# A change to a kernel

A Trainium2 kernel in raw Bass. Each change is traced through the code before it is run; then its result is given, and at the end why.

## The inputs

The reference program's inputs, by name, type and shape:

~~~text
L0_attn_resid: float32 [2, 1024, 128]
L0_attn_norm_w: float32 [128]
L0_attn_skip_w: float32 [256, 128]
L0_attn_in_w: float32 [256, 128]
L0_attn_conv_w: float32 [256, 1, 4]
L0_attn_conv_b: float32 [256]
L0_attn_Wd1: float32 [64, 256]
L0_attn_Wd2_w: float32 [256, 64]
L0_attn_Wd2_b: float32 [256]
L0_attn_WB: float32 [16, 256]
L0_attn_WC: float32 [16, 256]
L0_attn_A_log: float32 [256, 16]
L0_attn_W_D: float32 [256]
L0_attn_out_w: float32 [128, 256]
L0_ffn_Wqkv: float32 [6, 128, 3072]
L0_ffn_q_scale: float32 [6, 64]
L0_ffn_k_scale: float32 [6, 64]
L0_ffn_Wo: float32 [6, 1024, 128]
L0_ffn_ln_g: float32 [6, 128]
L0_ffn_ln_b: float32 [6, 128]
L0_ffn_W1: float32 [6, 128, 682]
L0_ffn_b1: float32 [6, 682]
L0_ffn_W2: float32 [6, 341, 128]
L0_ffn_b2: float32 [6, 128]
L0_c: float32 [2, 128]
L0_wmod: float32 [128, 768]
~~~

## The kernel

This version passes the check below. Parts that the changes do not touch are left out, as marked.

~~~python
from contextlib import ExitStack
import numpy as np
import concourse.bass as bass
from concourse import mybir
F32 = mybir.dt.float32
BF16 = mybir.dt.bfloat16
ALU = mybir.AluOpType
ACT = mybir.ActivationFunctionType
AX = mybir.AxisListType
P = 128
B, L, D = 2, 1024, 128
T = B * L
TILES = T // P
CH = 512
NCH = T // CH
E, N, DDELTA, DCONV = 256, 16, 64, 4
HALVES = E // P
EPS = 1e-5
DEPTH, HEADS, DH, WIN = 6, 16, 64, 32
INNER = HEADS * DH
PAIRS = HEADS // 2
STEP = 256
PHASE = PAIRS * L // STEP
NSTEPS = PHASE * B * 6
# ... lines 25 to 28 left out
PAD = WIN
# ... lines 30 to 32 left out
def wait(eng, sem, value):
    if isinstance(value, int) and value <= 0:
        return
    eng.wait_ge(sem, value)
def load_set(nc, act, k):
    act.add_instruction(mybir.InstLoadActFuncSet(name=nc.get_next_instruction_name(), act_func_set_id=k))
def bcast_last(ap, n):
    return ap.unsqueeze(len(ap.shape)).to_broadcast(list(ap.shape) + [n])
def mamba_block(nc, d, keep):
    with ExitStack() as ctx:
# ... lines 43 to 46 left out
        XT, XRES, XS, MOD, ident, ones, epsc = (keep[k] for k in ("XT", "XRES", "XS", "MOD", "ident", "ones", "epsc"))
        W, QKS, QK4, TC, TS, MASKB, identb = (keep[k] for k in ("W", "QKS", "QK4", "TC", "TS", "MASKB", "identb"))
        ps = keep["ps"]
# ... lines 50 to 52 left out
        XC = sb("XC", [P, HALVES, T])
# ... lines 54 to 65 left out
        cols = sb("cols", [P, HALVES, 3])
# ... lines 67 to 73 left out
        HC = [scr[:, 8, :], scr[:, 9, :]]
        AEP = ps[:, 0:2, :].rearrange("p a b -> p (a b)")
        B_rows = nc.dram_tensor("B_rows", (N, T), F32).ap()
# ... lines 77 to 116 left out
        def _(sp):
# ... lines 118 to 121 left out
            for dst, src in ((norm_w[:], d["norm_w"]), (w_in[:], d["in_wT"]), (w_tap[:], d["conv_rows"]),
                             (w_skip[:], d["skip_wT"])):
                sp.dma_start(dst, src).then_inc(ld_in, 16)
            for dst, src in ((cols[:], d["cols"]), (w_cat[:], d["w_cat"]), (w_d2[:], d["Wd2T"]),
                             (a_log[:], d["A_log"]), (w_out[:], d["out_wT"])):
                sp.dma_start(dst, src).then_inc(ld_w, 16)
            sp.dma_start(QKS[:], d["qks"]).then_inc(ld_qks, 16)
            sp.dma_start(MASK, d["mask"]).then_inc(ld_mask, 16)
            def fetch(b, n, k):
                src = B_rows[bass.ds(n, 1), b * L:(b + 1) * L].to_broadcast([P, L])
                sp.dma_start(BQ[k], src).then_inc(b_in[k], 16)
# ... lines 133 to 144 left out
            for t in range(3):
                sp.dma_start(W[:, :, t, :], d["Wqkv"][0, :, t * INNER:(t + 1) * INNER]
# ... lines 147 to 167 left out
        def _(pe):
            def turn(c):
                pe.wait_ge(ld_x[c], 16)
                wait(pe, s_xt, c - 1)
                for k in range(CH // P):
                    mm = nc.tensor.transpose(ps[:, c % 2, k * P:(k + 1) * P], x_in[:, c * 4 + k, :], ident[:])
                mm.then_inc(s_xtp, 1)
# ... lines 175 to 186 left out
            def conv(c, h, bank):
                pe.wait_ge(xn, c + 1)
                for tap in range(DCONV):
                    mm = nc.tensor.matmul(ps[:, bank, :], w_tap[:, tap, h * P:(h + 1) * P], xn_cols(c, tap),
                                          start=(tap == 0), stop=(tap == DCONV - 1))
                mm.then_inc(conv_ps, 1)
# ... lines 193 to 195 left out
            def cat(c, bank):
                pe.wait_ge(xc, 2 * c + 2)
                for h in range(HALVES):
                    mm = nc.tensor.matmul(ps[0:DDELTA + 2 * N, bank, :], w_cat[:, h, :], chunk(XC[:, h, :], c),
                                          start=(h == 0), stop=(h == HALVES - 1))
                mm.then_inc(cat_ps, 1)
# ... lines 202 to 213 left out
            for j in range(6):
                mm = nc.tensor.matmul(ps[:, 7, j * B:(j + 1) * B], w_mod[:, j * D:(j + 1) * D], cT[:],
                                      start=True, stop=True)
            mm.then_inc(s_mod, 1)
# ... lines 218 to 269 left out
            def spread(b, n):
                wait(pe, hc, (b * N + n) * HALVES)
                row = ident[DDELTA:DDELTA + 2 * N, DDELTA + N + n:DDELTA + N + n + 1].to_broadcast([2 * N, P])
                for k in range(2):
                    mm = nc.tensor.matmul(ps[:, 2 + k, :], row,
                                          MID[DDELTA:DDELTA + 2 * N, b * L + k * CH:b * L + (k + 1) * CH],
                                          start=True, stop=True)
                mm.then_inc(c_ps, 1)
            def state(b, n, h, first=False, last=False):
# ... lines 279 to 281 left out
                for k in range(2):
                    mm = nc.tensor.matmul(ps[:, 4 + 2 * h + k, :], ident[:], HC[h][:, k * CH:(k + 1) * CH],
                                          start=first, stop=last, skip_group_check=True)
                mm.then_inc(yacc, 1)
# ... lines 286 to 301 left out
            def out(c):
                pe.wait_ge(y_g, max(4, 2 * c + 2))
                for h in range(HALVES):
                    mm = nc.tensor.matmul(ps[:, c, :], w_out[:, h, :], chunk(XC[:, h, :], c),
                                          start=(h == 0), stop=(h == HALVES - 1))
                mm.then_inc(o_ps, 1)
# ... lines 308 to 328 left out
        def _(act):
            def turned(c):
                act.wait_ge(s_xtp, c + 1)
                nc.scalar.copy(chunk(XT, c), ps[:, c % 2, :]).then_inc(s_xt, 1)
# ... lines 333 to 335 left out
            def inverse(c):
# ... lines 337 to 339 left out
                nc.scalar.activation(RST[:, c, :], RST[:, c, :], ACT.Exp, scale=-0.5).then_inc(rstd, 1)
# ... lines 341 to 343 left out
            def level(c):
# ... lines 345 to 347 left out
                nc.scalar.activation(RMS[:, c, :], RMS[:, c, :], ACT.Exp, scale=-0.5).then_inc(r_rstd, 1)
            def silu(c, h, bank):
                act.wait_ge(conv_ps, 2 * c + h + 1)
                nc.scalar.activation(chunk(XC[:, h, :], c), ps[:, bank, :], ACT.Silu,
                                     bias=cols[:, h, 0:1]).then_inc(xc, 1)
# ... lines 353 to 355 left out
            def middle(c, bank):
                act.wait_ge(cat_ps, c + 1)
                nc.scalar.copy(chunk(MID, c), ps[0:DDELTA + 2 * N, bank, :]).then_inc(mid, 1)
            def soft(c, banks):
                for h in range(HALVES):
                    n = 2 * c + h
                    act.wait_ge(dl_ps, n + 1)
                    nc.scalar.activation(SOFT[:, n, :], ps[:, banks[h], :], ACT.Abs,
                                         bias=cols[:, h, 1:2]).then_inc(sp_abs, 1)
                act.wait_ge(sp_abs, 2 * c + 2)
                both = SOFT[:, 2 * c:2 * c + 2, :]
                nc.scalar.activation(both, both, ACT.Exp, scale=-1.0).then_inc(sp_exp, 1)
# ... lines 368 to 388 left out
            nc.scalar.activation(a_neg[:], a_log[:], ACT.Exp).then_inc(s_aexp, 1)
# ... lines 390 to 417 left out
            def decay(b, n, h):
                t = (b * N + n) * HALVES + h
                wait(act, scan, t)
                nc.scalar.activation(AEP, DL[:, h, b * L:(b + 1) * L], ACT.Exp,
                                     scale=a_neg[:, h, bass.ds(n, 1)]).then_inc(ae, 1)
# ... lines 423 to 433 left out
            def inverse2(c):
# ... lines 435 to 437 left out
                nc.scalar.activation(RST[:, c, :], RST[:, c, :], ACT.Exp, scale=-0.5).then_inc(rstd2, 1)
            def upper(c):
                act.wait_ge(z2, c + 1)
                nc.scalar.activation(XS[0:D // 2, c // 2, PAD + (c % 2) * CH:PAD + (c % 2 + 1) * CH],
                                     CEN[0:D // 2, c, :], ACT.Identity, bias=MOD[0:D // 2, 3, c // 2:c // 2 + 1],
                                     scale=MOD[0:D // 2, 4, c // 2:c // 2 + 1]).then_inc(xs_ready, 1)
# ... lines 444 to 456 left out
        def _(dve):
# ... lines 458 to 460 left out
            def scaled(c):
                dve.wait_ge(rstd, c + 1)
                dve.wait_ge(sq, c + 1)
                nc.vector.tensor_tensor(CEN[:, c, :], CEN[:, c, :], RST[:, c, :], ALU.mult).then_inc(z, 1)
            def normed(c):
                dve.wait_ge(r_rstd, c + 1)
                dve.wait_ge(hh, c + 1)
                nc.vector.tensor_tensor(xn_cols(c), chunk(H1, c), RMS[:, c, :], ALU.mult).then_inc(xn, 1)
# ... lines 469 to 482 left out
            for i, j in enumerate((2, 5)):
                nc.vector.tensor_scalar(gtmp[:, i, 0, :], MOD[:, j, :], 0.0, 2.0, ALU.is_ge, ALU.mult).then_inc(s_modf, 1)
                nc.vector.scalar_tensor_tensor(gtmp[:, i, 1, :], MOD[:, j, :], -1.0, MOD[:, j, :],
                                               ALU.mult, ALU.max).then_inc(s_modf, 1)
# ... lines 487 to 489 left out
            for i, j in enumerate((2, 5)):
                nc.vector.scalar_tensor_tensor(MOD[:, j, :], gtmp[:, i, 0, :], -1.0, gtmp[:, i, 1, :],
                                               ALU.add, ALU.mult).then_inc(s_modf, 1)
            dve.wait_ge(s_aexp, 1)
            nc.vector.tensor_scalar(a_neg[:], a_neg[:], -1.0, None, ALU.mult).then_inc(s_aneg, 1)
            def relu(c, banks):
                for h in range(HALVES):
                    n = 2 * c + h
                    dve.wait_ge(sp_abs, n + 1)
                    nc.vector.tensor_scalar(chunk(DL[:, h, :], c), ps[:, banks[h], :], cols[:, h, 1:2], 0.0,
# ... lines 500 to 516 left out
            def do_scan(b, n, h):
# ... lines 518 to 521 left out
                nc.vector.tensor_tensor_scan(HS[h], AEP, DU[h], 0.0, ALU.mult, ALU.add).then_inc(scan, 1)
            def do_hc(b, n, h):
# ... lines 524 to 527 left out
                nc.vector.tensor_tensor(HC[h], HS[h], ps[:, 2:4, :].rearrange("p a b -> p (a b)"),
                                        ALU.mult).then_inc(hc, 1)
            for b in range(B):
# ... lines 531 to 542 left out
                for h in range(HALVES):
                    dve.wait_ge(yacc, (b + 1) * N * HALVES - 1 + h)
                    v = XC[:, h, b * L:(b + 1) * L]
                    nc.vector.scalar_tensor_tensor(v, v, cols[:, h, 2:3],
                                                   ps[:, 4 + 2 * h:6 + 2 * h, :].rearrange("p a b -> p (a b)"),
                                                   ALU.mult, ALU.add).then_inc(y_d, 1)
            def residual(c):
# ... lines 550 to 552 left out
                nc.vector.scalar_tensor_tensor(chunk(XRES, c), chunk(H1, c), modcol(2, c // 2), chunk(XT, c),
                                               ALU.mult, ALU.add).then_inc(x_new, 1)
# ... lines 555 to 560 left out
            def scaled2(c):
                dve.wait_ge(rstd2, c + 1)
                dve.wait_ge(sq2, c + 1)
                nc.vector.tensor_tensor(CEN[:, c, :], CEN[:, c, :], RST[:, c, :], ALU.mult).then_inc(z2, 1)
# ... lines 565 to 578 left out
        def _(pool):
            nc.gpsimd.memset(ident[:], 0.0).then_inc(s_id0, 1)
            pool.wait_ge(s_id0, 1)
            nc.gpsimd.affine_select(out=ident[:], in_=ident[:], compare_op=ALU.not_equal, fill=1.0, base=0,
# ... lines 583 to 586 left out
            nc.gpsimd.memset(XS[:, :, 0:PAD + 1], 0.0).then_inc(s_pads, 1)
            pool.wait_ge(ld_in, 64)
            nc.gpsimd.tensor_scalar(w_in[:], w_in[:], norm_w[:, 0:1], None, ALU.mult).then_inc(s_fold, 1)
            nc.gpsimd.tensor_scalar(w_skip[:], w_skip[:], norm_w[:, 0:1], None, ALU.mult).then_inc(s_taps, 1)
            pool.wait_ge(s_fold, 1)
            pool.wait_ge(s_pads, 2)
            nc.gpsimd.tensor_tensor(w_tap[:], w_tap[:], w_in[:].unsqueeze(1).to_broadcast([P, DCONV, E]),
                                    ALU.mult).then_inc(s_taps, 1)
            pool.wait_ge(s_modf, 2)
            for c in range(NCH):
                pool.wait_ge(z, c + 1)
                nc.gpsimd.tensor_scalar(chunk(H1, c), CEN[:, c, :], modcol(1, c // 2), modcol(0, c // 2),
                                        ALU.mult, ALU.add).then_inc(hh, 1)
            pool.wait_ge(ld_mask, 16)
            pool.wait_ge(s_id, 1)
            nc.gpsimd.tensor_copy(MASKB[:].rearrange("p f h c -> p (f h c)"), MASK).then_inc(s_half, 1)
            nc.gpsimd.tensor_copy(identb[:], ident[:])
# ... lines 604 to 606 left out
            def drives(c, h):
# ... lines 608 to 611 left out
                nc.gpsimd.tensor_tensor(u, DL[:, h, c * CH:(c + 1) * CH], XC[:, h, c * CH:(c + 1) * CH],
                                        ALU.mult).then_inc(u_done, 1)
            def scale_table(k):
# ... lines 615 to 618 left out
                nc.gpsimd.tensor_tensor(piece, piece, QK4[:].rearrange("p x h d -> p (x h d)"), ALU.mult).then_inc(tabs, 1)
            def drive(b, m, k, h):
# ... lines 621 to 624 left out
                nc.gpsimd.tensor_tensor(DU[h], U[:, h, b * L:(b + 1) * L], BQ[k], ALU.mult).then_inc(du, 1)
            def gate(c, h):
# ... lines 627 to 629 left out
                nc.gpsimd.tensor_tensor(v, v, chunk(SK[:, h, :], c), ALU.mult).then_inc(y_g, 1)
# ... lines 631 to 659 left out
            for c in range(NCH):
                pool.wait_ge(z2, c + 1)
                lo = PAD + 1 + (c % 2) * CH
                nc.gpsimd.tensor_scalar(XS[D // 2:D, c // 2, lo:lo + CH], CEN[D // 2:D, c, :],
                                        MOD[D // 2:D, 4, c // 2:c // 2 + 1], MOD[D // 2:D, 3, c // 2:c // 2 + 1],
                                        ALU.mult, ALU.add).then_inc(xs_ready, 1)
def transformer_block(nc, d, keep):
    with ExitStack() as ctx:
# ... lines 668 to 671 left out
        XT, XRES, XS, MOD, ident, ones, epsc = (keep[k] for k in ("XT", "XRES", "XS", "MOD", "ident", "ones", "epsc"))
        W, QKS, QK4, MASKB, identb = (keep[k] for k in ("W", "QKS", "QK4", "MASKB", "identb"))
        ps = keep["ps"]
        WO = sb("WO", [P, PAIRS, D])
# ... lines 676 to 678 left out
        TC = keep["TC"] + [sb("TC1", [P, L // P, 2 * P])]
        TS = keep["TS"] + [sb("TS1", [P, L // P, 2 * P])]
        lnb = sb("lnb", [P, 1])
        LEAST = sb("LEAST", [P, 8])
        QKT = sb("QKT", [P, 2, PAD + L])
        V = sb("V", [P, 16, 4, DH + 1])
        OT = sb("OT", [P, 2, PAIRS, CH])
        CEN = sb("CEN", [P, 2, CH])
        DEV = sb("DEV", [P, 2, CH])
        HID = sb("HID", [P, 2, 3, CH])
        SQ = sb("SQ", [P, 2, 8, DH])
        PC = sb("PC", [P, 2, 8, DH])
        PS = sb("PS", [P, 2, 8, DH])
        QK = sb("QK", [P, 2, 8, DH])
# ... lines 693 to 695 left out
        PR = sb("PR", [P, 2, 2, P])
        PT = sb("PT", [P, 2, 2, P])
        RC = sb("RC", [P, 2, 4])
        ON = sb("ON", [P, 2, 4, DH])
        OUT = OT[:].rearrange("p c k m -> p (c k m)")[:, 0:T].rearrange("p (n m) -> p n m", m=D)
# ... lines 701 to 705 left out
        (qk_ps, v_ps, sq, v_cp, ss, ssm, lns, rn, prods, rot, qk, qkT_ps, qkT, s_ps, mn, pr, pT_ps, pT, o_ps,
         rc, on, oT_ps, oT) = (sem("a_" + k) for k in (
             "qk_ps", "v_ps", "sq", "v_cp", "ss", "ssm", "lns", "rn", "prods", "rot", "qk", "qkT_ps", "qkT", "s_ps",
             "mn", "pr", "pT_ps", "pT", "o_ps", "rc", "on", "oT_ps", "oT"))
# ... lines 710 to 721 left out
        def x_cols(b, c):
            return XS[:, b, PAD + c * CH:PAD + (c + 1) * CH]
        def x_halves(b, c):
            lo = PAD + c * CH
# ... lines 726 to 730 left out
        def _(sp):
            def load_pair(l, i):
                sp.dma_start(W[:, i, :, :], qkv_dram[l, :, i]).then_inc(w_pair[i], 16)
# ... lines 734 to 736 left out
            def load_w1(l):
                sp.dma_start(W1[:], d["W1"][l]).then_inc(w_1, 16)
            def load_w2(l):
                sp.dma_start(W2[:, 0:2, :], d["W2"][l, 0:256, :].rearrange("(k p) m -> p k m", p=P)).then_inc(w_2, 16)
                sp.dma_start(W2[0:DI - 256, 2, :], d["W2"][l, 256:DI, :]).then_inc(w_2, 16)
            load_tables(1)
            sp.wait_ge(s_vz, 1)
            sp.dma_start(VEC[:, 0:3, :], d["vec3"]).then_inc(ld_vec, 16)
            for part in range(2):
                for m, (lo_, size) in enumerate(MT):
                    sp.dma_start(VEC[0:size, 3 + 3 * part + m, :],
                                 d["b1T"][part * DI + lo_:part * DI + lo_ + size, :]).then_inc(ld_vec, 16)
            sp.dma_start(WO[:], wo_dram[0]).then_inc(w_o, 16)
            load_w1(0)
            load_w2(0)
            sp.wait_ge(s_ones, 2)
            sp.wait_ge(s_v0, 1)
            for n in range(NSTEPS + PHASE):
                u, t = n % PHASE, n // PHASE - 1
                if n < NSTEPS:
                    b, l, i, s, par = place(n)
                    sp.wait_ge(v_cp, n + 1)
                    if n >= 4:
                        sp.wait_ge(v_sh[n % 4], 32 * (n // 4))
                    k0 = 2 * (n % 8)
                    k1 = k0 + 1 if s == 0 else k0
                    sp.dma_start(V[WIN:P, k0:k0 + 2, 2:4, :], V[0:P - WIN, k0:k0 + 2, 0:2, :]).then_inc(v_sh[n % 4], 16)
                    sp.dma_start(V[0:WIN, k1:k0 + 2, 2:4, :], V[P - WIN:P, k1 - 1:k0 + 1, 0:2, :]).then_inc(v_sh[n % 4], 16)
                    if b == 1 and s == 3 and l + 1 < DEPTH:
                        sp.wait_ge(v_ps, n + 1)
                        wait(sp, w_pair[i], 16 * l)
                        load_pair(l + 1, i)
                    if u == 2 and b == 0 and 1 <= l < DEPTH - 1:
                        sp.wait_ge(prods, n - 2)
                        wait(sp, w_tab[(l + 1) % 2], 32 * ((l + 2) // 2 - 1))
                        load_tables(l + 1)
                if t >= 1 and t % 2 == 1 and t < 2 * DEPTH - 1:
                    l = t // 2 + 1
                    if u == U_WO[1] + 1:
                        sp.wait_ge(wo_ps, 2 * t + 2)
                        sp.wait_ge(w_o, 16 * l)
                        sp.dma_start(WO[:], wo_dram[l]).then_inc(w_o, 16)
                    if u == U_FFN + 1:
                        sp.wait_ge(up_ps, 6 * t + 6)
                        sp.wait_ge(w_1, 16 * l)
                        load_w1(l)
                        sp.wait_ge(w2_ps, 2 * t + 2)
                        sp.wait_ge(w_2, 32 * l)
                        load_w2(l)
            for c in range(NCH):
                sp.wait_ge(fcp, c + 1)
                sp.dma_start(d["out"][:, 4 * c:4 * c + 4, :], OUT[:, 4 * c:4 * c + 4, :]).then_inc(stored[c], 16)
            for c in range(NCH):
                sp.wait_ge(stored[c], 16)
            for i in range(PAIRS):
                sp.wait_ge(w_pair[i], 16 * (DEPTH - 1))
            for i in range(2):
                sp.wait_ge(w_tab[i], 32 * (DEPTH // 2 - 1 + i))
            for k in range(4):
                sp.wait_ge(v_sh[k], 8 * NSTEPS)
            sp.wait_ge(ld_vec, 16 * 7)
# ... lines 798 to 805 stand in the diff
                m = n - 8
                if not 0 <= m < NSTEPS:
                    return
                wait(pe, pr, min(n - 5, NSTEPS))
                wait(pe, oT, m)
# ... lines 811 to 817 stand in the diff
                if not 0 <= m < NSTEPS:
                    return
                b, l, i, s, par = place(m)
                if m == 0:
                    pe.wait_ge(s_ones, 2)
# ... lines 823 to 835 stand in the diff
                mm.then_inc(s_ps, 1)
            def values(n):
                m = n - 7
                if not 0 <= m < NSTEPS:
                    return
# ... lines 841 to 853 stand in the diff
            def qk_transposed(n):
                m = n - 3
                if not 0 <= m < NSTEPS:
                    return
                pe.wait_ge(qk, m + 1)
                wait(pe, qkT, m)
                for x in range(2):
                    for k in range(2):
                        src = QK[:, m % 2, :, :].rearrange("p (k x h) d -> p k x (h d)", k=2, x=2)[:, k, x, :]
                        mm = nc.tensor.transpose(ps[:, 2, (x * 2 + k) * P:(x * 2 + k + 1) * P], src, ident[:])
                mm.then_inc(qkT_ps, 1)
            def project(n):
                if n >= NSTEPS:
                    return
                b, l, i, s, par = place(n)
                if s == 0 and b == 0:
                    wait(pe, w_pair[i], 16 * l)
                if s % 2 == 0 and i == 0 and l > 0:
                    pe.wait_ge(x2, 2 * (n // PHASE - 2) + s // 2 + 1)
                wait(pe, prods, n - 1)
                cols = [XS[:, b, PAD + s * STEP + k * P:PAD + s * STEP + (k + 1) * P] for k in range(2)]
                for k in range(2):
                    mm = nc.tensor.matmul(ps[:, par, k * 2 * P:(k + 1) * 2 * P], cols[k],
# ... lines 877 to 885 stand in the diff
                if not 0 <= m < NSTEPS:
# ... lines 887 to 895 stand in the diff
                if t % 2 == 0 and c == 0:
                    pe.wait_ge(w_o, 16 * (l + 1))
                pe.wait_ge(oT, PHASE * (t + 1) - 2 + 2 * c)
                if c == 0:
                    wait(pe, x2, 2 * t - 1)
                if c == 1:
                    pe.wait_ge(lnv, k0)
                for k in range(PAIRS):
                    mm = nc.tensor.matmul(ps[:, 7, :], WO[:, k, :], OT[:, c, k, :], start=(k == 0), stop=(k == PAIRS - 1))
                mm.then_inc(wo_ps, 1)
            def mean(t, c):
                k0 = 2 * t + c
                pe.wait_ge(x1, k0 + 1)
                nc.tensor.matmul(ps[:, 7, :], ones[:], x_cols(t % 2, c), start=True, stop=True).then_inc(mean_ps, 1)
            def var(t, c):
                k0 = 2 * t + c
                pe.wait_ge(fsq, k0 + 1)
                pe.wait_ge(cen, k0 + 1)
                nc.tensor.matmul(ps[:, 7, :], ones[:], DEV[:, c, :], start=True, stop=True).then_inc(var_ps, 1)
            def feed_forward(t, n):
                l = t // 2
                banks = (7, (n + 1) % 2)
                if t % 2 == 0:
                    pe.wait_ge(w_1, 16 * (l + 1))
                pe.wait_ge(lnv, 2 * t + 2)
                pe.wait_ge(prods, min(n, NSTEPS))
                for k in range(6):
                    c, m = k // 3, k % 3
                    m0, size = MT[m]
                    pe.wait_ge(xg, 2 * t + c + 1)
                    if k >= 2:
                        pe.wait_ge(gel, 6 * t + k - 1)
                    nc.tensor.matmul(ps[0:size, banks[k % 2], :], W1[:, DI + m0:DI + m0 + size], CEN[:, c, :],
                                     start=True, stop=True).then_inc(gate_ps, 1)
                for k in range(6):
                    c, m = k // 3, k % 3
                    m0, size = MT[m]
                    if k < 2:
                        pe.wait_ge(gel, 6 * t + 5 + k)
                    else:
                        pe.wait_ge(hid, 6 * t + k - 1)
                    nc.tensor.matmul(ps[0:size, banks[k % 2], :], W1[:, m0:m0 + size], CEN[:, c, :],
                                     start=True, stop=True).then_inc(up_ps, 1)
                if t % 2 == 0:
                    pe.wait_ge(w_2, 32 * (l + 1))
                for c in range(2):
                    pe.wait_ge(hid, 6 * t + 5 + c)
                    for m, (m0, size) in enumerate(MT):
                        mm = nc.tensor.matmul(ps[:, banks[c], :], W2[0:size, m, :], HID[0:size, c, m, :],
                                              start=(m == 0), stop=(m == 2))
                    mm.then_inc(w2_ps, 1)
            for n in range(NSTEPS + PHASE):
                u, t = n % PHASE, n // PHASE - 1
                out_transposed(n)
                scores(n)
                values(n)
                qk_transposed(n)
                if u == U_FFN + 1 and t >= 0:
                    pe.wait_ge(x2, 2 * t + 2)
                project(n)
                p_transposed(n)
                if t >= 0:
                    for c in range(2):
                        if u == U_WO[c]:
                            out_proj(t, c)
                        if u == U_MEAN[c]:
                            mean(t, c)
                        if u == U_VAR[c]:
                            var(t, c)
                    if u == U_FFN:
                        feed_forward(t, n)
            for c in range(NCH):
                pe.wait_ge(fin, c + 1)
                for k in range(4):
                    mm = nc.tensor.transpose(ps[:, 2 + c, k * P:(k + 1) * P], XT[:, c * CH + k * P:c * CH + (k + 1) * P],
                                             ident[:])
                mm.then_inc(fT_ps, 1)
        @block.scalar
        def _(act):
            load_set(nc, act, EXP_LN)
            act.wait_ge(s_lnb, 1)
            def root(n):
                m = n - 2
                if not 0 <= m < NSTEPS:
                    return
                act.wait_ge(lns, m + 1)
                wait(act, qk, m - 1)
                nc.scalar.activation(RN[:, m % 2, :], SS[:, m % 2, :], ACT.Exp, scale=-0.5, bias=lnb[:]).then_inc(rn, 1)
            def exponents(n):
                m = n - 5
                if not 0 <= m < NSTEPS:
                    return
                act.wait_ge(mn, m + 1)
                wait(act, pT_ps, m - 1)
# ... lines 990 to 996 stand in the diff
                m = n - 8
                if not 0 <= m < NSTEPS:
                    return
                b, l, i, s, par = place(m)
                act.wait_ge(oT_ps, m + 1)
                act.wait_ge(s_ps, min(n - 4, NSTEPS))
# ... lines 1003 to 1009 stand in the diff
                    return
                b, l, i, s, par = place(m)
                act.wait_ge(qkT_ps, m + 1)
                wait(act, s_ps, m - 2)
                c0 = PAD + s * STEP
                nc.scalar.copy(QKT[:, :, c0:c0 + STEP], ps[:, 2, :].rearrange("p (x c) -> p x c", x=2)).then_inc(qkT, 1)
            def squares(n):
                if n >= NSTEPS:
                    return
                act.wait_ge(qk_ps, n + 1)
                wait(act, ss, n - 1)
                nc.scalar.activation(SQ[:, n % 2, :, :].rearrange("p a d -> p (a d)"), ps[:, n % 2, :],
                                     ACT.Square).then_inc(sq, 1)
            def copy_p(n):
                m = n - 6
                if not 0 <= m < NSTEPS:
# ... lines 1026 to 1043 stand in the diff
                    return
                act.wait_ge(ssm, m + 1)
                nc.scalar.activation(SS[:, m % 2, :], SS[:, m % 2, :], ACT.Ln, scale=LN_SCALE).then_inc(lns, 1)
            def deviation(t, c):
                act.wait_ge(cen, 2 * t + c + 1)
                nc.scalar.activation(DEV[:, c, :], CEN[:, c, :], ACT.Square).then_inc(fsq, 1)
            def inverse(t, c):
                k0 = 2 * t + c
                act.wait_ge(var_ps, k0 + 1)
                nc.scalar.activation(DEV[:, c, :], ps[:, 7, :], ACT.Ln, bias=epsc[:]).then_inc(lnv, 1)
                act.wait_ge(lnv, k0 + 1)
                nc.scalar.activation(DEV[:, c, :], DEV[:, c, :], ACT.Exp, scale=-0.5).then_inc(rstd, 1)
            def gates(t, n):
                banks = (7, (n + 1) % 2)
                if t == 0:
                    act.wait_ge(ld_vec, 16 * 7)
                for k in range(6):
                    c, m = k // 3, k % 3
                    m0, size = MT[m]
                    act.wait_ge(gate_ps, 6 * t + k + 1)
                    wait(act, w2_ps, 2 * t)
                    nc.scalar.activation(HID[0:size, c, m, :], ps[0:size, banks[k % 2], :], ACT.Gelu,
                                         bias=vec(6 + m, t // 2, size)).then_inc(gel, 1)
            for n in range(NSTEPS + PHASE):
                u, t = n % PHASE, n // PHASE - 1
                root(n)
                exponents(n)
                copy_out(n)
                if u == U_FFN and t >= 0:
                    logs(n)
                    load_set(nc, act, GELU)
                copy_qk(n)
                squares(n)
                copy_p(n)
                copy_v(n)
                if u == U_FFN and t >= 0:
                    gates(t, n)
                    load_set(nc, act, EXP_LN)
                else:
                    logs(n)
                if t >= 0:
                    for c in range(2):
                        if u == U_MEAN[c] + 1:
                            deviation(t, c)
                        if u == U_VAR[c]:
                            inverse(t, c)
            for c in range(NCH):
                act.wait_ge(fT_ps, c + 1)
                nc.scalar.copy(OUT[:, 4 * c:4 * c + 4, :].rearrange("p k m -> p (k m)"), ps[:, 2 + c, :]).then_inc(fcp, 1)
        @block.vector
        def _(dve):
            dve.wait_ge(s_least, 1)
            def least(n):
                m = n - 5
                if not 0 <= m < NSTEPS:
                    return
# ... lines 1100 to 1119 stand in the diff
                    return
                dve.wait_ge(sq, m + 1)
                wait(dve, rn, m - 1)
                nc.vector.tensor_reduce(SS[:, m % 2, :], SQ[:, m % 2, :, :], AX.X, ALU.add).then_inc(ss, 1)
                dve.wait_ge(ss, m + 1)
                nc.vector.tensor_tensor(SS[:, m % 2, :], SS[:, m % 2, :], LEAST[:], ALU.max).then_inc(ssm, 1)
            def tables(n):
                m = n - 1
                if not 0 <= m < NSTEPS:
                    return
                b, l, i, s, par = place(m)
                if i == 0 and b == 0:
                    wait(dve, tabs, 8 * (l - 1) + 2 * s + 2)
                dve.wait_ge(sq, m + 1)
                wait(dve, rot, m - 1)
                src = ps[:, par, :].rearrange("p (k c) -> p k c", k=2)
                nc.vector.tensor_tensor(PC[:, par, :, :].rearrange("p (k a) d -> p k (a d)", k=2), src,
                                        TC[l % 2][:, 2 * s:2 * s + 2, :], ALU.mult)
                nc.vector.tensor_tensor(PS[:, par, :, :].rearrange("p (k a) d -> p k (a d)", k=2), src,
                                        TS[l % 2][:, 2 * s:2 * s + 2, :], ALU.mult).then_inc(prods, 1)
            def add_attn(t, c):
                dve.wait_ge(wo_ps, 2 * t + c + 1)
                for half, x in x_halves(t % 2, c):
                    add = nc.vector.tensor_tensor(x, x, ps[half, 7, :], ALU.add)
                add.then_inc(x1, 1)
            def centre(t, c):
                dve.wait_ge(mean_ps, 2 * t + c + 1)
                dve.wait_ge(x1, 2 * t + c + 1)
                wait(dve, up_ps, 6 * t)
                nc.vector.tensor_tensor(CEN[:, c, :], x_cols(t % 2, c), ps[:, 7, :], ALU.subtract).then_inc(cen, 1)
            def hidden(t, n):
                banks = (7, (n + 1) % 2)
                for k in range(6):
                    c, m = k // 3, k % 3
                    m0, size = MT[m]
                    dve.wait_ge(up_ps, 6 * t + k + 1)
                    dve.wait_ge(gel, 6 * t + k + 1)
                    nc.vector.scalar_tensor_tensor(HID[0:size, c, m, :], ps[0:size, banks[k % 2], :], vec(3 + m, t // 2, size),
                                                   HID[0:size, c, m, :], ALU.add, ALU.mult).then_inc(hid, 1)
            def add_ffn(t, n):
                banks = (7, (n + 1) % 2)
                if t == 0:
                    dve.wait_ge(ld_vec, 16 * 7)
                for c in range(2):
                    dve.wait_ge(w2_ps, 2 * t + c + 1)
                    for half, x in x_halves(t % 2, c):
                        add = nc.vector.scalar_tensor_tensor(x, ps[half, banks[c], :], VEC[half, 2, t // 2:t // 2 + 1], x,
                                                             ALU.add, ALU.add)
                    add.then_inc(x2, 1)
            for n in range(NSTEPS + PHASE):
                u, t = n % PHASE, n // PHASE - 1
                least(n)
                normalise(n)
                norms(n)
                tables(n)
                if t >= 0:
                    for c in range(2):
                        if u == U_WO[c]:
                            add_attn(t, c)
                        if u == U_MEAN[c]:
# ... lines 1180 to 1183 left out
            for c in range(NCH):
                dve.wait_ge(x2, 4 * DEPTH)
                for half, x in x_halves(c // 2, c % 2):
                    o = slice(c * CH, (c + 1) * CH)
                    last = nc.vector.scalar_tensor_tensor(XT[half, o], x, MOD[half, 5, c // 2:c // 2 + 1],
                                                          XRES[half, o], ALU.mult, ALU.add)
                last.then_inc(fin, 1)
        @block.gpsimd
        def _(pool):
            nc.gpsimd.memset(VEC[:], 0.0).then_inc(s_vz, 1)
            nc.gpsimd.memset(V[:, :, :, DH:DH + 1], 1.0).then_inc(s_ones, 1)
            nc.gpsimd.memset(QKT[:, :, 0:PAD], 0.0).then_inc(s_ones, 1)
            pool.wait_ge(s_ones, 2)
            nc.gpsimd.memset(V[0:WIN, 0:16:8, 2:4, :], 0.0).then_inc(s_v0, 1)
# ... lines 1198 to 1203 left out
            def scale_tables(l, j):
                pool.wait_ge(q4, 2 * l)
                pool.wait_ge(w_tab[l % 2], 32 * ((l + 1) // 2))
                for tab in (TC, TS):
                    piece = tab[l % 2][:, 2 * j:2 * j + 2, :]
                    nc.gpsimd.tensor_tensor(piece, piece, QK4[:].rearrange("p x h d -> p (x h d)").unsqueeze(1)
                                            .to_broadcast([P, 2, 2 * P]), ALU.mult).then_inc(tabs, 1)
            def rotate(n):
                m = n - 1
                if not 0 <= m < NSTEPS:
# ... lines 1214 to 1216 left out
                par, hd = m % 2, DH // 2
                nc.gpsimd.tensor_tensor(QK[:, par, :, 0:hd], PC[:, par, :, 0:hd], PS[:, par, :, hd:DH], ALU.add)
                nc.gpsimd.tensor_tensor(QK[:, par, :, hd:DH], PC[:, par, :, hd:DH], PS[:, par, :, 0:hd],
# ... lines 1220 to 1222 left out
                nc.gpsimd.tensor_tensor(QK[:, par, :, :], QK[:, par, :, :], bcast_last(RN[:, par, :], DH),
                                        ALU.mult).then_inc(qk, 1)
            def affine(t, c):
# ... lines 1226 to 1231 left out
                nc.gpsimd.tensor_tensor(CEN[:, c, :], CEN[:, c, :], DEV[:, c, :], ALU.mult).then_inc(z, 1)
                pool.wait_ge(z, k0 + 1)
                nc.gpsimd.tensor_scalar(CEN[:, c, :], CEN[:, c, :], vec(0, t // 2), vec(1, t // 2),
                                        ALU.mult, ALU.add).then_inc(xg, 1)
            for n in range(NSTEPS + PHASE):
# ... lines 1237 to 1247 left out
def adaln_kernel(nc, d):
    with ExitStack() as ctx:
        def sb(name, shape, dt=F32):
            return ctx.enter_context(nc.sbuf_tensor(name, shape, dt))
        keep = {
            "XT": sb("XT", [P, T]),
            "XRES": sb("XRES", [P, T]),
            "XS": sb("XS", [P, B, PAD + L + 1]),
            "MOD": sb("MOD", [P, 6, B]),
            "ident": sb("ident", [P, P]),
            "ones": sb("ones", [P, P]),
            "epsc": sb("epsc", [P, 1]),
            "W": sb("W", [P, PAIRS, 3, P]),
            "QKS": sb("QKS", [P, DEPTH, 2, DH]),
            "QK4": sb("QK4", [P, 2, 2, DH]),
            "TC": [sb("TC0", [P, L // P, 2 * P])],
            "TS": [sb("TS0", [P, L // P, 2 * P])],
            "MASKB": sb("MASKB", [P, 2, 2, P], BF16),
            "identb": sb("identb", [P, P], BF16),
            "ps": ctx.enter_context(nc.psum_tensor("ps", [P, 8, CH], F32)),
# ... lines 1268 to 1270 left out
def rotary_tables():
    half = np.arange(0, DH, 2, dtype=np.float32)
    inv_freq = (np.float32(1.0) / np.float32(10000.0) ** (half / np.float32(DH))).astype(np.float32)
    t = np.arange(L, dtype=np.float32)
    freqs = t[:, None] * inv_freq[None, :]
    base = ((half + np.float32(0.4 * DH)) / np.float32(1.4 * DH)).astype(np.float32)
    power = (t - L // 2) / (WIN // 2)
    scale = (base[None, :].astype(np.float64) ** power[:, None].astype(np.float64)).astype(np.float32)
    cos, sin = np.cos(freqs), np.sin(freqs)
    c2, s2 = np.concatenate([cos, cos], -1), np.concatenate([sin, -sin], -1)
    sc2 = np.concatenate([scale, scale], -1)
    out = []
    for tab in (c2, s2):
        qk = np.stack([tab * sc2 * np.float32(-np.sqrt(DH)), tab * (np.float32(1.0) / sc2)], 1)
        qk = np.repeat(qk[:, :, None, :], 2, axis=2).reshape(L // P, P, 4 * DH)
        out.append(np.ascontiguousarray(qk.transpose(1, 0, 2)).astype(np.float32))
    return out
def score_mask():
    q = np.arange(P)[:, None] % WIN
    c = np.arange(2 * WIN)[None, :]
    ok = (c >= q) & (c <= q + WIN)
    m = np.where(ok, 0.0, FAR).astype(np.float32)
    m = np.broadcast_to(m[:, None, None, None, :], (P, 2, 2, 2, 2 * WIN)).copy()
    m[0:WIN, 1, :, 0, 0:WIN] = FAR
    return m.reshape(P, -1)
def kernel(**inputs):
# ... lines 1297 to 1311 left out
    d = {
# ... lines 1313 to 1318 left out
        "cols": give("cols", np.concatenate([halves(m["conv_b"]), halves(m["Wd2_b"]), halves(m["W_D"])], 2)),
# ... lines 1320 to 1330 left out
        "qks": give("qks", np.broadcast_to(np.stack([f["q_scale"], f["k_scale"]], 1)[None], (P, DEPTH, 2, DH))),
# ... lines 1332 to 1339 left out
~~~

## The check

Each version is built for the chip and then run in the instruction-level simulator with its race detector on. The run must end, and the outputs must be finite and agree with the reference within bounds. A version can fail by a data race, a semaphore race, a deadlock, NaN or inf, wrong values, a read of memory that it has not written, or a refusal by the build. The simulator fills memory that was never written with NaN and refuses most reads of bytes that still belong to an earlier tile.

## Change 1, to the kernel above

~~~diff
--- before.py
+++ after.py
@@ -798,8 +798,9 @@
             sp.wait_ge(w_o, 16 * DEPTH)
             sp.wait_ge(w_1, 16 * DEPTH)
             sp.wait_ge(w_2, 32 * DEPTH)
-        def slot_quad(j):
-            return (j % 4) // 2, (j // 4) * 2 + j % 2
+        def window(slot, quad):
+            return quad // 2 * 4 + slot * 2 + quad % 2
+        spread_tiles = [(0, 0), (1, 2), (0, 1), (1, 3), (0, 2), (1, 0), (0, 3), (1, 1)]
         @block.tensor
         def _(pe):
             def out_transposed(n):
@@ -811,7 +812,7 @@
                 pe.wait_ge(on, m + 1)
                 for k in range(2):
                     src = ON[:, m % 2, :, :].rearrange("p (k h) d -> p k (h d)", k=2)[:, k, :]
-                    mm = nc.tensor.transpose(ps[:, 4, (1 + k) * P:(2 + k) * P], src, ident[:])
+                    mm = nc.tensor.transpose(ps[:, 3, (1 + k) * P:(2 + k) * P], src, ident[:])
                 mm.then_inc(oT_ps, 1)
             def scores(n):
                 m = n - 5
@@ -823,13 +824,12 @@
                 wait(pe, pr, m)
                 wait(pe, oT, m - 3)
                 for h in range(2):
-                    nc.tensor.matmul(ps[:, 4 + h, 0:P], identb[:], MASKB[:, int(s == 0), h, :], start=True, stop=True)
+                    nc.tensor.matmul(ps[:, 3 + h, 0:P], identb[:], MASKB[:, int(s == 0), h, :], start=True, stop=True)
                 pe.wait_ge(qkT, m + 1)
-                for h in range(2):
-                    for j in range(8):
-                        slot, quad = slot_quad(j)
-                        c0 = PAD + s * STEP + j * WIN
-                        mm = nc.tensor.matmul(ps[32 * quad:32 * quad + 32, 4 + h, slot * DH:(slot + 1) * DH],
+                for slot in range(2):
+                    for h, quad in spread_tiles:
+                        c0 = PAD + s * STEP + window(slot, quad) * WIN
+                        mm = nc.tensor.matmul(ps[32 * quad:32 * quad + 32, 3 + h, slot * DH:(slot + 1) * DH],
                                               QKT[DH * h:DH * h + DH, 0, c0:c0 + WIN],
                                               QKT[DH * h:DH * h + DH, 1, c0 - WIN:c0 + WIN],
                                               start=False, stop=True, skip_group_check=True)
@@ -841,13 +841,12 @@
                 pe.wait_ge(pT, m + 1)
                 pe.wait_ge(v_sh[m % 4], 32 * (m // 4 + 1))
                 wait(pe, on, m)
+                wait(pe, v_cp, min(n, NSTEPS))
                 for h in range(2):
-                    for j in (0, 2, 1, 3, 4, 6, 5, 7):
-                        slot, quad = slot_quad(j)
+                    for slot, quad in spread_tiles:
+                        j = window(slot, quad)
                         r = slice(64 * slot, 64 * slot + 64)
-                        q = j % 4
-                        g = (j // 4) * 2 + h
-                        mm = nc.tensor.matmul(ps[32 * q:32 * q + 32, 6, g * (DH + 1):(g + 1) * (DH + 1)],
+                        mm = nc.tensor.matmul(ps[32 * quad:32 * quad + 32, 5 + slot, h * (DH + 1):(h + 1) * (DH + 1)],
                                               PT[r, m % 2, h, 32 * quad:32 * quad + 32],
                                               V[r, 2 * (m % 8) + j // 4, 2 * (1 - j % 2) + h, :], start=True, stop=True)
                 mm.then_inc(o_ps, 1)
@@ -877,9 +876,9 @@
                                           W[:, i, 0:2, :].rearrange("p t m -> p (t m)"), start=True, stop=True)
                 mm.then_inc(qk_ps, 1)
                 wait(pe, v_cp, n)
-                wait(pe, pT, n - 6)
+                wait(pe, on, n - 6)
                 for k in range(2):
-                    mm = nc.tensor.matmul(ps[:, 3, k * P:(k + 1) * P], cols[k], W[:, i, 2, :], start=True, stop=True)
+                    mm = nc.tensor.matmul(ps[:, 5, (2 + k) * P:(3 + k) * P], cols[k], W[:, i, 2, :], start=True, stop=True)
                 mm.then_inc(v_ps, 1)
             def p_transposed(n):
                 m = n - 6
@@ -887,9 +886,9 @@
                     return
                 pe.wait_ge(pr, m + 1)
                 wait(pe, pT, m)
-                wait(pe, v_cp, min(n, NSTEPS))
+                wait(pe, on, m)
                 for h in range(2):
-                    mm = nc.tensor.transpose(ps[:, 3, (2 + h) * P:(3 + h) * P], PR[:, m % 2, h, :], ident[:])
+                    mm = nc.tensor.transpose(ps[:, 6, (2 + h) * P:(3 + h) * P], PR[:, m % 2, h, :], ident[:])
                 mm.then_inc(pT_ps, 1)
             def out_proj(t, c):
                 l, k0 = t // 2, 2 * t + c
@@ -990,7 +989,7 @@
                 for h in range(2):
                     for slot in range(2):
                         e = nc.scalar.activation(PR[:, m % 2, h, slot * DH:(slot + 1) * DH],
-                                                 ps[:, 4 + h, slot * DH:(slot + 1) * DH], ACT.Exp, scale=-1.0,
+                                                 ps[:, 3 + h, slot * DH:(slot + 1) * DH], ACT.Exp, scale=-1.0,
                                                  bias=MN[:, m % 2, 2 * h + slot:2 * h + slot + 1])
                 e.then_inc(pr, 1)
             def copy_out(n):
@@ -1003,7 +1002,8 @@
                 act.wait_ge(mn, min(n - 4, NSTEPS))
                 if i == 0 and m >= PHASE:
                     act.wait_ge(wo_ps, 2 * (m // PHASE - 1) + s // 2 + 1)
-                nc.scalar.copy(OT[:, s // 2, i, (s % 2) * STEP:(s % 2 + 1) * STEP], ps[:, 4, P:3 * P]).then_inc(oT, 1)
+                nc.scalar.copy(OT[:, s // 2, i, (s % 2) * STEP:(s % 2 + 1) * STEP].rearrange("p (w k c) -> p k w c", w=2, k=2),
+                               ps[:, 3, P:3 * P].rearrange("p (k w c) -> p k w c", k=2, w=2)).then_inc(oT, 1)
             def copy_qk(n):
                 m = n - 3
                 if not 0 <= m < NSTEPS:
@@ -1026,18 +1026,17 @@
                     return
                 act.wait_ge(pT_ps, m + 1)
                 wait(act, o_ps, m - 1)
-                nc.scalar.copy(PT[:, m % 2, :, :].rearrange("p h q -> p (h q)"), ps[:, 3, 2 * P:4 * P]).then_inc(pT, 1)
+                nc.scalar.copy(PT[:, m % 2, :, :].rearrange("p h q -> p (h q)"), ps[:, 6, 2 * P:4 * P]).then_inc(pT, 1)
             def copy_v(n):
                 if n >= NSTEPS:
                     return
                 act.wait_ge(v_ps, n + 1)
                 if n < 6:
                     act.wait_ge(s_ones, 2)
-                wait(act, pT_ps, n - 5)
                 wait(act, o_ps, n - 7)
                 k0 = 2 * (n % 8)
                 nc.scalar.copy(V[:, k0:k0 + 2, 0:2, 0:DH],
-                               ps[:, 3, 0:2 * P].rearrange("p (k a d) -> p k a d", k=2, d=DH)).then_inc(v_cp, 1)
+                               ps[:, 5, 2 * P:4 * P].rearrange("p (k a d) -> p k a d", k=2, d=DH)).then_inc(v_cp, 1)
             def logs(n):
                 m = n - 1
                 if not 0 <= m < NSTEPS:
@@ -1100,20 +1099,21 @@
                 dve.wait_ge(s_ps, m + 1)
                 wait(dve, pr, m - 1)
                 nc.vector.tensor_reduce(MN[:, m % 2, :].rearrange("p (h a) -> p h a", h=2),
-                                        ps[:, 4:6, 0:P].rearrange("p h (a d) -> p h a d", d=DH),
+                                        ps[:, 3:5, 0:P].rearrange("p h (a d) -> p h a d", d=DH),
                                         AX.X, ALU.min).then_inc(mn, 1)
             def normalise(n):
                 m = n - 7
                 if not 0 <= m < NSTEPS:
                     return
                 dve.wait_ge(o_ps, m + 1)
-                o = ps[:, 6, 0:4 * (DH + 1)].rearrange("p (a d) -> p a d", d=DH + 1)
+                o = ps[:, 5:7, 0:2 * (DH + 1)].rearrange("p s (h d) -> p s h d", h=2)
+                inv = RC[:, m % 2, :].rearrange("p (s h) -> p s h", s=2)
                 wait(dve, on, m - 1)
-                nc.vector.reciprocal(RC[:, m % 2, :].unsqueeze(2), o[:, :, DH:DH + 1]).then_inc(rc, 1)
+                nc.vector.reciprocal(inv.unsqueeze(3), o[:, :, :, DH:DH + 1]).then_inc(rc, 1)
                 dve.wait_ge(rc, m + 1)
                 wait(dve, oT_ps, m - 1)
-                nc.vector.tensor_tensor(ON[:, m % 2, :, :], o[:, :, 0:DH], bcast_last(RC[:, m % 2, :], DH),
-                                        ALU.mult).then_inc(on, 1)
+                nc.vector.tensor_tensor(ON[:, m % 2, :, :].rearrange("p (s h) d -> p s h d", s=2), o[:, :, :, 0:DH],
+                                        bcast_last(inv, DH), ALU.mult).then_inc(on, 1)
             def norms(n):
                 m = n - 1
                 if not 0 <= m < NSTEPS:
~~~

### Trace

1. Hunks in order.
- `slot_quad` is replaced by `window(slot, quad)` and `spread_tiles`.
- `out_transposed`: bank 4 becomes bank 3, columns 128:384.
- `scores`: banks 4/5 become 3/4, with a new loop order and `c0`.
- `values`: new wait on `v_cp`; the output goes to bank `5 + slot`, partitions `32*quad`, columns `h*65`.
- `project`: the `pT` wait becomes `on`; v goes to bank 5, columns 256:512.
- `p_transposed`: the `v_cp` wait becomes `on`; output goes to bank 6, columns 256:512.
- `exponents`: reads banks 3/4.
- `copy_out`: reads bank 3 with a permuted pattern.
- `copy_p`: reads bank 6.
- `copy_v`: drops the `pT_ps` wait and reads bank 5.
- `least`: reads banks 3:5.
- `normalise`: reads banks 5:7 through new 4-D views.

2. The mapping. `window(slot, quad)` gives, for slot 0, quads 0..3 → 0,1,4,5, and for slot 1 → 2,3,6,7. All eight windows appear once. `spread_tiles` lists each pair (0..1, 0..3) exactly once. The old `slot_quad(j)` gave j=2 → (1,0), j=4 → (0,2), j=7 → (1,3); `window(1,0)=2`, `window(0,2)=4`, `window(1,3)=7`. The new function is the exact inverse.

3. `scores`. Each (h, slot, quad) writes the same cells with the same `c0`. The mask matmuls, `start=True`, come first and cover all 128 partitions × columns 0:128 of bank `3+h`. The score matmuls then accumulate once each. `out_transposed(n)` comes earlier on PE, and the next transpose, in iteration n+1, waits `pr >= min(n-4, NSTEPS)`, so nothing clears bank 3's bits in the middle of the group. Row tile `64*h` goes to bank `3+h`, which leaves one row tile per bank. `score_mask` marks slot 0, partitions 0:32, which is still window 0.

4. `values` data. `PT[r, ., h, 32*quad:...]` holds the keys of the slot on its partitions and the queries of the quad on its columns. Does V match? For j=2 (slot 1, tokens 64..95) the keys are tokens 32..95, `j%2=0` picks the shifted copy, and shifted partitions 64:128 hold tokens 32..95. For j=5 (slot 0, quad 3) tile k0+1 is read unshifted at 0:64, tokens 128..191, and the queries 160..191 need keys 128..191. Both fit. The 16 outputs (bank `5+slot`, quad, h) are disjoint single matmuls, and columns 0:130 stay clear of 256:512. `start=True` clears bits only, so the data in 256:512 survives.

5. Output layout. `o` is [p, s, h, d] and ON index is `s*2+h`. `out_transposed` splits `(k h)`, so k is now the slot. PSUM column `128 + k*128 + quad*32 + q` holds token `window*32 + q = (quad//2)*128 + slot*64 + (quad%2)*32 + q`. In `copy_out` the source `(k w c)` has c=64, w=quad//2, c=(quad%2)*32+q. The destination `(w k c)` has offset `w*128 + k*64 + c`, equal to the token. Both views are [128,2,2,64] and the permutation is right. `inv.unsqueeze(3)` is [128,2,2,1] like `o[:,:,:,64:65]`, and `bcast_last(inv, DH)` is [128,2,2,64]. Each DVE instruction has one PSUM input and three free dims. RC is written by the reciprocal and read after `rc >= m+1`.

6. Banks 3 and 4. The users of old banks 4/5 moved together with unchanged waits. `scores` waits `pr >= m` and `oT >= m-3`; for n=9 that is copy_out m=0, which read the transposes of iteration 8. `copy_out(n)` waits `s_ps` and `mn >= n-4`, that is scores(n) and least(n). `least(n+1)` needs scores(n+1), which waits on `oT` from copy_out(n). `exponents` waits `mn`. These orderings close the banks.

7. Bank 5, PE against readers. The Trainium skill, page "PSUM — Partial Sum Buffer", says two engines on one bank × quadrant collide even at disjoint columns and even read against read, so the unit is the bank × quadrant.
- `values(n)` against `copy_v(n-1)`: `v_cp >= n`; closed by the new line.
- `values(n)` against `normalise(n-1)`: `on >= m`.
- v matmuls of `project(n)` against `normalise(n)`: m=n-7 raises `on` to n-6, and the wait is `on >= n-6`. At n=7 it is 1, at n=383 it is 377.
- `copy_v(n)` against `normalise(n)`: `v_ps >= n+1` follows that `on` wait. `normalise(n+1)` waits `o_ps` from `values(n+1)`, which waits `v_cp >= n+1`. The reads are ordered both ways.
- The dropped `pT_ps` wait guarded bank 3, which `copy_v` no longer reads. `project(n)` keeps `v_cp >= n`.

8. Bank 6.
- `p_transposed(n)`, m=n-6, waits `on >= n-6`, the end of normalise(n), and `pT >= m`, copy_p(n-1). At n=6 both are 0 and no earlier attention access to the bank exists.
- `copy_p(n)` waits `pT_ps`, so it follows normalise(n).
- `values(n+1)` waits `pT >= n-5`, which is copy_p(n), and `normalise(n+1)` follows `values(n+1)`.
- The dropped `v_cp` wait guarded bank 3 only.
- The two PE writers, `values` and the transposes, are separated by `on`, which follows `o_ps`.

9. Can the new waits form a cycle? PE in iteration n runs `values`, then stalls in `project` until `on >= n-6`. DVE runs `least(n)`, which needs scores(n), already issued, and `pr >= n-6` from exponents(n-1). Then `normalise(n)` needs values(n) and `oT_ps >= n-8` from out_transposed(n-1). Earlier DVE work of iteration n-1 needs, among others, `sq` from squares(n-2), `rn`, `rot`, at `U_FFN` `gel` from gates(n-1), and `wo_ps`/`mean_ps`/`up_ps`/`w2_ps` from PE iteration n-1 or before, all issued ahead of PE iteration n. None needs `project(n)`. For `values(n)` the wait is on `copy_v(n-1)`, whose ACT predecessors need, among others, PE iteration n-1 and DVE `mn` of n-1; at `U_FFN`, `logs` comes before `copy_v` and needs DVE `ssm` of n-1 too, and `gates` comes after `copy_v`. The final values are reachable: `v_cp` tops at 384, matching `min(n, NSTEPS)`; `p_transposed` at m=383 needs `on >= 383` of 384. The Pool lines are partly left out, and no changed wait names a Pool semaphore.

10. The tail. The final transposes write banks `2+c`, so 2..5, after `fin`. On DVE `fin` waits `x2 >= 24`, which comes from the last `add_ffn` through `w2_ps`. Bank 5's last readers are normalise(390) and copy_v(383). `out_transposed(391)` waits `on >= 384` and `values(384)` waits `v_cp >= 384`, both earlier on the PE queue. Bank 3's last reader, copy_out m=383, is covered by `out_proj`'s `oT >= 32*12 - 2 + 2 = 384`. Bank 4's last reader by `pr >= 384` in `out_transposed`.

11. Unwritten reads. `normalise` reads columns 0:130 of banks 5 and 6 on all partitions, which `values` fills across four quads and two h. `copy_v` and `copy_p` read 256:512, which `project` and the transposes write whole. Each output stays inside one bank and starts at partition 0/32/64/96. No allocation changes.

12. Weighing. The index maps invert exactly, every shared bank has waits in both directions, and no cycle was found. The riskiest new access is bank 5, shared by `copy_v` on ScalarE and `normalise` on VectorE; `wait(pe, on, n - 6)` in `project` and `wait(pe, v_cp, min(n, NSTEPS))` in `values` close it. The version is expected to pass.

Verdict before the run: it passes the check (chance of passing: 88 in 100).

### Result

The version passed the check. It also gave the right result on a Trainium2 chip.

## Why change 1 passed

A near version failed with a data race:

~~~text
PsumBankConflict: PSUM bank conflict (core 0): PE WRITE(ps) and the earlier PE WRITE(ps) both use PSUM bank 6, partitions 64-95, and nothing orders them: the earlier instruction is PE instruction #400 and engine PE is only synchronized with PE instructions through #380. PSUM collision: two Tensor Engine matmuls from different row tiles (stationary operands at SBUF partitions 64 and 0, tiling mode 64x32) write the same PSUM bank quadrant (partitions 64-95 and 64-95) without ordering. The PE array runs different row tiles of one tiling mode concurrently; on trn2 this is NRT error 1004 (PSUM_COLLISION) at 4 or more fp32 columns per matmul and silently wrong sums at 1-2 columns.
[cut]
~~~

From that version to this one (the hunks that bear on the fault; 10 others are left out):

~~~diff
--- before.py
+++ after.py
@@ -842,10 +842,10 @@
                 pe.wait_ge(v_sh[m % 4], 32 * (m // 4 + 1))
                 wait(pe, on, m)
+                wait(pe, v_cp, min(n, NSTEPS))
                 for h in range(2):
                     for slot, quad in spread_tiles:
                         j = window(slot, quad)
                         r = slice(64 * slot, 64 * slot + 64)
-                        g = slot * 2 + h
-                        mm = nc.tensor.matmul(ps[32 * quad:32 * quad + 32, 6, g * (DH + 1):(g + 1) * (DH + 1)],
+                        mm = nc.tensor.matmul(ps[32 * quad:32 * quad + 32, 5 + slot, h * (DH + 1):(h + 1) * (DH + 1)],
                                               PT[r, m % 2, h, 32 * quad:32 * quad + 32],
                                               V[r, 2 * (m % 8) + j // 4, 2 * (1 - j % 2) + h, :], start=True, stop=True)
~~~

The weakest place is `values`. Its stationary operand is `PT[r, ...]` with `r = slice(64 * slot, 64 * slot + 64)`, so the slot is the PE row tile, and `spread_tiles` alternates the slot on every matmul. In the near version all 16 matmuls wrote `ps[32 * quad:32 * quad + 32, 6, ...]`: every quad is used by both slots, so rows 64 and 0 wrote one bank quadrant with no wait between. The message names that: bank 6, partitions 64-95, stationary operands at 64 and 0. That is quad 2, likely `(1, 2)` followed by `(0, 2)`.

The rule is in the message and in the Trainium skill, page "PSUM — Partial Sum Buffer": different row tiles of one tiling mode must not write one bank × quadrant unsynchronized, even at disjoint columns. The line `5 + slot` gives each row tile its own bank.

The kernel before the change also wrote bank 6, but to quadrant `q = j % 4`: slot 0 has j = 0, 1, 4, 5 (q 0, 1) and slot 1 has j = 2, 3, 6, 7 (q 2, 3), so no quadrant saw both row tiles.

Bank 5 is now shared with the v projection; `wait(pe, v_cp, min(n, NSTEPS))` in `values` keeps those matmuls off `copy_v`'s read.

The trace in hindsight. Steps 6 to 9 carried the verdict: every bank shared between engines has waits both ways, with no cycle. One detail of step 9 is false: `exponents(k)` raises `pr` to k-4, so the wait `pr >= n-6` in `least(n)` is met by exponents(n-2), not exponents(n-1); the producer is earlier than stated, so the conclusion of no cycle stands. The row-tile hazard was tested only for `scores` (step 3). For `values`, step 4 recorded bank `5+slot` and `r` but checked only that the 16 outputs are disjoint, which the near version's also were; it never said that `5 + slot` keeps the two row tiles apart. Step 12 therefore ranked the `copy_v`/`normalise` sharing of bank 5 first and left this risk unnamed. Step 9 rested partly on left-out Pool lines; the run ending settles that doubt, and the reference match settles the permutation of step 5.

To carry over. When a change moves the outputs or the order of small matmuls of one tiling mode whose stationary operands start at different SBUF partitions, list bank × quadrant per row tile and check that no pair is shared without a wait or an explicit drain; disjoint columns do not separate them.
